# A change to a kernel

A Trainium2 kernel in Tile for eight cores. Each change is traced through the code before it is run; then its result is given, and at the end why.

## The inputs

From the reference program:

~~~python
kernel_name = 'mk_xattn_ffn_d2_seqx_r4_cdb3c2'
~~~

The reference program's inputs, by name, type and shape, before any split over the cores:

~~~text
x: bfloat16 [32, 128, 1024]
ctx_4096: bfloat16 [32, 128, 1024]
L0_ffn_W_base: bfloat16 [1024, 1024]
L0_ffn_b_base: bfloat16 [1024]
L0_ffn_W_router: bfloat16 [8, 1024]
L0_ffn_A_stack: bfloat16 [8, 16, 1024]
L0_ffn_B_stack: bfloat16 [8, 1024, 16]
L1_xattn_Wq: bfloat16 [128, 128]
L1_xattn_bq: bfloat16 [128]
L1_xattn_Wk: bfloat16 [128, 128]
L1_xattn_bk: bfloat16 [128]
L1_xattn_Wv: bfloat16 [128, 128]
L1_xattn_bv: bfloat16 [128]
L1_xattn_Wo: bfloat16 [128, 128]
L1_xattn_bo: bfloat16 [128]
L1_ffn_A: bfloat16 [4, 16, 1024]
L1_ffn_B: bfloat16 [4, 1024, 16]
L1_ffn_Wr: bfloat16 [4, 1024]
~~~

## The kernel

This version passes the check below.

~~~python
import numpy as np
import ml_dtypes
import concourse.bass as bass
import concourse.tile as tile
from concourse import mybir
from concourse.libnrt import PhysicalAddress, get_dma_mask_from_physical, logical_to_physical_core_id
F32 = mybir.dt.float32
BF = mybir.dt.bfloat16
ALU = mybir.AluOpType
ACT = mybir.ActivationFunctionType
AX = mybir.AxisListType
NB = 4
NEG = -1.0e30
def input_shard_spec():
    s = ("core_a", "core_b", "hbm")
    return {"x": (s, None, None), "ctx_4096": (s, None, None)}
def _dft_tables():
    l = np.arange(128)
    f, fi, h = np.arange(65), np.arange(1, 64), np.arange(64) + 0.5
    def c(ff):
        return np.cos(2 * np.pi * np.outer(ff, l) / 128)
    def s(ff):
        return -np.sin(2 * np.pi * np.outer(ff, l) / 128)
    def clamp(m):
        m = m.copy()
        m[:, 127] -= m.sum(1)
        return m
    w = np.full((65, 1), 2.0)
    w[0] = w[64] = 1.0
    g = np.vstack([w * c(f), 2 * s(fi)]) / 128
    go = 2 / 128 * np.vstack([c(h), s(h)])
    half = np.zeros((128, 128))
    half[127, :] = 0.5
    return [
        np.vstack([c(f), s(fi)]).T, np.vstack([s(f), c(fi)]).T,
        np.vstack([c(f), c(fi)]).T, np.vstack([s(f), -s(fi)]).T,
        clamp(np.vstack([c(h), c(h)])).T, clamp(np.vstack([s(h), -s(h)])).T,
        np.vstack([c(f), -s(fi)]).T, np.vstack([s(f), -c(fi)]).T,
        np.vstack([c(h), -s(h)]).T, np.vstack([s(h), -c(h)]).T,
        g, 0.5 * g, 0.5 * go, half, np.eye(128),
    ]
def _tables():
    dft = np.concatenate(_dft_tables(), axis=1)
    p = np.arange(128)
    h, t = p // 16, p % 16
    sel = np.zeros((128, 16, 128))
    for i in range(16):
        sel[:, i, :] = (t[:, None] == i) & (h[:, None] == p[None, :] // 16)
    key = np.arange(32)
    mask = np.where((key[None] >= t[:, None]) & (key[None] <= t[:, None] + 15), 0.0, NEG)
    hm = (h[:, None] == np.arange(8)[None]).astype(float)
    rest = np.concatenate([sel.reshape(128, -1), mask, hm], axis=1)
    return dft.astype(ml_dtypes.bfloat16), rest.astype(ml_dtypes.bfloat16)
def kernel(tc, ins, outs):
    nc = tc.nc
    out = outs[0]
    V, S, G, T = nc.vector, nc.scalar, nc.gpsimd, nc.tensor
    dft_np, rest_np = _tables()
    dft_d = nc.inline_tensor(dft_np, name="dft_tab")
    rest_d = nc.inline_tensor(rest_np, name="rest_tab")
    from contextlib import ExitStack
    es = ExitStack()
    with es:
        cst = es.enter_context(tc.tile_pool(name="cst", bufs=1))
        psA_pool = es.enter_context(tc.tile_pool(name="psA", bufs=3, space=bass.MemoryType.PSUM))
        psB_pool = es.enter_context(tc.tile_pool(name="psB", bufs=2, space=bass.MemoryType.PSUM))
        sm = es.enter_context(tc.tile_pool(name="sm", bufs=3))
        def psA():
            return psA_pool.tile([128, 1024], F32, name="psA", tag="psA")
        def psB():
            return psB_pool.tile([128, 512], F32, name="psB", tag="psB")
        def psBb():
            return psB_pool.tile([128, 1024], BF, name="psBb", tag="psB")
        xs, cs = [], []
        dft = cst.tile([128, 15 * 128], BF, name="dft")
        rest = cst.tile([128, 16 * 128 + 40], BF, name="rest")
        for b in range(NB):
            xb = cst.tile([128, 1024], BF, name=f"x{b}")
            cb = cst.tile([128, 1040], BF, name=f"c{b}")
            xs.append(xb)
            cs.append(cb)
        nc.sync.dma_start(out=xs[0][:], in_=ins["x"][0])
        nc.scalar.dma_start(out=dft[:], in_=dft_d[:])
        nc.sync.dma_start(out=cs[0][:, 8:1032], in_=ins["ctx_4096"][0])
        for b in range(1, NB):
            nc.sync.dma_start(out=xs[b][:], in_=ins["x"][b])
            nc.sync.dma_start(out=cs[b][:, 8:1032], in_=ins["ctx_4096"][b])
        for b in range(NB):
            G.memset(cs[b][:, 0:8], 0.0)
            G.memset(cs[b][:, 1032:1040], 0.0)
        MA, MC, MB, MD, MBo, MDo, ME, MF, MEo, MFo, MG, MGe, MGo, MH, ID = [
            dft[:, i * 128:(i + 1) * 128] for i in range(15)]
        NS = 1
        ptbd = [cst.tile([128, 16, 8, 4, 16], BF, name=f"ptbd{i}") for i in range(NS)]
        vz = [cst.tile([128, 16, 8, 32], BF, name=f"vz{i}") for i in range(NS)]
        for i in range(NS):
            G.memset(ptbd[i][:], 0.0)
            G.memset(vz[i][:], 0.0)
        recv = nc.dram_tensor("recv_buf", [7, NB, 128, 1024], BF)
        bqko = cst.tile([128, 3], BF, name="bqko")
        brow = cst.tile([1, 1024], BF, name="brow")
        bvraw = cst.tile([1, 128], BF, name="bvraw")
        ones = cst.tile([1, 128], BF, name="ones")
        mhalf = cst.tile([128, 1], F32, name="mhalf")
        V.memset(mhalf[:], -0.5)
        A0T = cst.tile([128, 8, 136], BF, name="A0T")
        WbT = cst.tile([128, 8, 1024], BF, name="WbT")
        B0T = cst.tile([128, 1024], BF, name="B0T")
        A1T = cst.tile([128, 8, 68], BF, name="A1T")
        B1T = cst.tile([64, 1024], BF, name="B1T")
        wT = cst.tile([128, 4, 128], BF, name="wT")
        bia = cst.tile([128, 3], F32, name="bia")
        valid = cst.tile([1, 1040], BF, name="valid")
        vexp = cst.tile([1, 64, 32], BF, name="vexp")
        hmf = cst.tile([128, 8], F32, name="hmf")
        es0 = ExitStack()
        w0 = es0.enter_context(tc.tile_pool(name="w0", bufs=1))
        A0raw = w0.tile([128, 1024], BF, name="A0raw")
        W0raw = w0.tile([8, 1024], BF, name="W0raw")
        B0raw = w0.tile([128, 8, 8, 16], BF, name="B0raw")
        A1raw = w0.tile([64, 1024], BF, name="A1raw")
        W1raw = w0.tile([4, 1024], BF, name="W1raw")
        B1raw = w0.tile([128, 8, 4, 16], BF, name="B1raw")
        Wbraw = w0.tile([128, 8, 1024], BF, name="Wbraw")
        wqkvo = w0.tile([128, 4, 128], BF, name="wqkvo")
        nc.scalar.dma_start(out=A0raw[:], in_=ins["L0_ffn_A_stack"].rearrange("e r d -> (e r) d"))
        nc.scalar.dma_start(out=W0raw[:], in_=ins["L0_ffn_W_router"][:, :])
        nc.scalar.dma_start(out=Wbraw[:], in_=ins["L0_ffn_W_base"].rearrange("(n p) d -> p n d", p=128))
        nc.scalar.dma_start(out=brow[:], in_=ins["L0_ffn_b_base"].rearrange("(a d) -> a d", a=1))
        for e in range(8):
            nc.gpsimd.dma_start(out=B0raw[:, :, e, :], in_=ins["L0_ffn_B_stack"][e].rearrange("(n p) r -> p n r", p=128))
        nc.scalar.dma_start(out=rest[:], in_=rest_d[:])
        for i, n in enumerate(["q", "k", "v", "o"]):
            nc.scalar.dma_start(out=wqkvo[:, i, :], in_=ins["L1_xattn_W" + n][:, :])
        for i, n in enumerate(["q", "k", "o"]):
            nc.scalar.dma_start(out=bqko[:, i:i + 1], in_=ins["L1_xattn_b" + n].rearrange("(d a) -> d a", a=1))
        nc.scalar.dma_start(out=bvraw[:], in_=ins["L1_xattn_bv"].rearrange("(a d) -> a d", a=1))
        nc.scalar.dma_start(out=A1raw[:], in_=ins["L1_ffn_A"].rearrange("e r d -> (e r) d"))
        nc.scalar.dma_start(out=W1raw[:], in_=ins["L1_ffn_Wr"][:, :])
        for e in range(4):
            nc.gpsimd.dma_start(out=B1raw[:, :, e, :], in_=ins["L1_ffn_B"][e].rearrange("(n p) r -> p n r", p=128))
        def windows(t):
            a = t[:, 0:1024]
            return bass.AP(a.tensor, a.offset, [list(a.ap[0]), [16, 64], [1, 32]])
        V.memset(ones[:], 1.0)
        V.memset(valid[:], 0.0)
        V.memset(valid[:, 8:1032], 1.0)
        G.tensor_copy(vexp[:], windows(valid))
        S.mul(bia[:, 0:1], bqko[:, 0:1], 0.25)
        S.copy(bia[:, 1:3], bqko[:, 1:3])
        sel = rest[:, 0:2048].rearrange("p (t c) -> p t c", t=16)
        mask = rest[:, 2048:2080]
        S.copy(hmf[:], rest[:, 2080:2088])
        def tr(ps, src, m):
            T.transpose(ps, src, ID[:m, :m])
        pst = psBb()
        for n in range(8):
            tr(pst[:, n * 128:(n + 1) * 128], A0raw[:, n * 128:(n + 1) * 128], 128)
        S.copy(A0T[:, :, 0:128], pst[:].rearrange("p (n c) -> p n c", n=8))
        pst = psBb()
        for n in range(8):
            tr(pst[:, n * 8:(n + 1) * 8], W0raw[:, n * 128:(n + 1) * 128], 8)
        S.copy(A0T[:, :, 128:136], pst[:, 0:64].rearrange("p (n c) -> p n c", n=8))
        for d in range(8):
            pst = psBb()
            for n in range(8):
                tr(pst[:, n * 128:(n + 1) * 128], Wbraw[:, n, d * 128:(d + 1) * 128], 128)
            S.copy(WbT[:, d, :], pst[:])
        pst = psBb()
        for n in range(8):
            tr(pst[:, n * 128:(n + 1) * 128], B0raw[:, n, :, :].rearrange("p e r -> p (e r)"), 128)
        S.copy(B0T[:], pst[:])
        pst = psBb()
        for n in range(4):
            tr(pst[:, n * 128:(n + 1) * 128], wqkvo[:, n, :], 128)
        S.copy(wT[:], pst[:, 0:512].rearrange("p (n c) -> p n c", n=4))
        pst = psBb()
        for n in range(8):
            tr(pst[:, n * 64:(n + 1) * 64], A1raw[:, n * 128:(n + 1) * 128], 64)
        S.copy(A1T[:, :, 0:64], pst[:, 0:512].rearrange("p (n c) -> p n c", n=8))
        pst = psBb()
        for n in range(8):
            tr(pst[:, n * 4:(n + 1) * 4], W1raw[:, n * 128:(n + 1) * 128], 4)
        S.copy(A1T[:, :, 64:68], pst[:, 0:32].rearrange("p (n c) -> p n c", n=8))
        pst = psBb()
        for n in range(8):
            tr(pst[0:64, n * 128:(n + 1) * 128], B1raw[:, n, :, :].rearrange("p e r -> p (e r)"), 128)
        S.copy(B1T[:], pst[0:64, :])
        es0.close()
        wk = es.enter_context(tc.tile_pool(name="wk", bufs=2, reuse_waits="tile"))
        w1 = es.enter_context(tc.tile_pool(name="w1", bufs=1, reuse_waits="tile"))
        def mm2(ps, lhsT, rhs, start, stop):
            for j in range(2):
                T.matmul(ps[:, j * 512:(j + 1) * 512], lhsT, rhs[:, j * 512:(j + 1) * 512], start=start, stop=stop)
        def layernorm(src, dst):
            st = sm.tile([128, 2, 6], F32, name="st")
            mv = sm.tile([128, 2], F32, name="mv")
            rs = sm.tile([128, 1], F32, name="rs")
            for j in range(2):
                V.bn_stats(out=st[:, j, :], in_=src[:, j * 512:(j + 1) * 512])
            V.bn_aggr(out=mv[:], in_=st[:])
            G.tensor_scalar(rs[:], mv[:, 1:2], 1e-5, None, ALU.add)
            G.tensor_tensor(rs[:], rs[:], mhalf[:], ALU.pow)
            V.tensor_scalar(dst, src, mv[:, 0:1], rs[:, 0:1], ALU.subtract, ALU.mult)
        def l0_attn(b):
            x, c = xs[b], cs[b][:, 8:1032]
            xn = wk.tile([128, 1024], BF, name="xn")
            layernorm(x[:], xn[:])
            sp = []
            for m in (MB, MD, MBo, MDo):
                p = psA()
                mm2(p, m, c, True, True)
                t = wk.tile([128, 1024], BF, name=f"sp{len(sp)}")
                S.copy(t[:], p[:])
                sp.append(t)
            Bt, Dt, Bo, Do = sp
            pr = []
            for m, t in ((MA, Bt), (MC, Dt)):
                p = psA()
                mm2(p, m, xn, True, True)
                q = wk.tile([128, 1024], BF, name=f"pr{len(pr)}", tag=f"pw{len(pr)}")
                V.tensor_tensor(q[:], p[:], t[:], ALU.mult)
                pr.append(q)
            cor = psA()
            for k in range(8):
                sl = slice(k * 128, (k + 1) * 128)
                T.matmul(cor[:, sl], pr[0][:, sl], MG, start=True, stop=False)
                T.matmul(cor[:, sl], pr[1][:, sl], MG, start=False, stop=True)
            top = sm.tile([128, 8, 8], F32, name="top")
            cr = wk.tile([128, 8, 128], F32, name="cr", bufs=1)
            v9 = sm.tile([128, 8], F32, name="v9")
            nv1 = sm.tile([128, 8], F32, name="nv1")
            ssum = sm.tile([128, 8], F32, name="ssum")
            rsum = sm.tile([128, 8], F32, name="rsum")
            e = wk.tile([128, 8, 128], F32, name="e", bufs=1)
            w = wk.tile([128, 8, 128], BF, name="w")
            for k in range(8):
                V.max(out=top[:, k, :], in_=cor[:, k * 128:(k + 1) * 128])
            V.tensor_scalar(nv1[:], top[:, :, 0], -1.0, None, ALU.mult)
            for k in range(8):
                S.activation(e[:, k, :], cor[:, k * 128:(k + 1) * 128], ACT.Exp, bias=nv1[:, k:k + 1])
                V.match_replace(out=cr[:, k, :], in_to_replace=top[:, k, :], in_values=cor[:, k * 128:(k + 1) * 128], imm_value=-3.0e38)
            V.tensor_reduce(v9[:], cr[:], AX.X, ALU.max)
            for k in range(8):
                V.scalar_tensor_tensor(w[:, k, :], cor[:, k * 128:(k + 1) * 128], v9[:, k:k + 1], e[:, k, :], ALU.is_ge, ALU.mult, accum_out=ssum[:, k:k + 1])
            V.reciprocal(rsum[:], ssum[:])
            wn = wk.tile([128, 8, 128], BF, name="wn")
            for k in range(8):
                V.tensor_scalar(wn[:, k, :], w[:, k, :], rsum[:, k:k + 1], None, ALU.mult)
            pt = psBb()
            for k in range(8):
                tr(pt[:, k * 128:(k + 1) * 128], wn[:, k, :], 128)
            wt = wk.tile([128, 1024], BF, name="wt")
            S.copy(wt[:], pt[:])
            prs = []
            for m, t in ((ME, Bt), (MF, Dt), (MEo, Bo), (MFo, Do)):
                p = psA()
                mm2(p, m, wt, True, True)
                q = wk.tile([128, 1024], BF, name=f"pw{len(prs)}")
                V.tensor_tensor(q[:], p[:], t[:], ALU.mult)
                prs.append(q)
            p = psA()
            mm2(p, ID, x, True, False)
            mm2(p, MH, c, False, False)
            for i, m in enumerate((MGe, MGe, MGo, MGo)):
                mm2(p, m, prs[i], False, i == 3)
            x1 = wk.tile([128, 1024], BF, name="x1")
            S.copy(x1[:], p[:])
            return x1
        def transpose_x(xn):
            pt = psBb()
            for k in range(8):
                tr(pt[:, k * 128:(k + 1) * 128], xn[:, k * 128:(k + 1) * 128], 128)
            xT = wk.tile([128, 8, 128], BF, name="xT")
            S.copy(xT[:], pt[:].rearrange("p (n c) -> p n c", n=8))
            return xT
        def moe_gate(hl, E, scale):
            nh = E * 16
            lg = sm.tile([128, 8], F32, name="lg")
            if E < 8:
                V.memset(lg[:], NEG)
            V.tensor_copy(lg[:, 0:E], hl[:, nh:nh + E])
            t8 = sm.tile([128, 8], F32, name="t8")
            V.max(out=t8[:], in_=lg[:])
            nm = sm.tile([128, 1], F32, name="nm")
            V.tensor_scalar(nm[:], t8[:, 0:1], -1.0, None, ALU.mult)
            ex = sm.tile([128, 8], F32, name="ex")
            S.activation(ex[:], lg[:], ACT.Exp, bias=nm[:, 0:1])
            g = sm.tile([128, 8], F32, name="g")
            gs = sm.tile([128, 1], F32, name="gs")
            V.scalar_tensor_tensor(g[:], lg[:], t8[:, 1:2], ex[:], ALU.is_ge, ALU.mult, accum_out=gs[:])
            gr = sm.tile([128, 1], F32, name="gr")
            V.reciprocal(gr[:], gs[:])
            V.tensor_scalar(g[:], g[:], gr[:, 0:1], scale, ALU.mult, ALU.mult)
            h = sm.tile([128, E, 16], BF, name=f"h{E}")
            V.tensor_tensor(h[:], hl[:, 0:nh].rearrange("p (e r) -> p e r", e=E), g[:, 0:E].unsqueeze(2).broadcast_to([128, E, 16]), ALU.mult)
            pt = psBb()
            tr(pt[0:nh, 0:128], h[:].rearrange("p e r -> p (e r)"), 128)
            hT = sm.tile([nh, 128], BF, name=f"hT{E}")
            V.tensor_copy(hT[:], pt[0:nh, 0:128])
            return hT
        def l0_ffn(b, x1):
            xn = wk.tile([128, 1024], BF, name="xn")
            layernorm(x1[:], xn[:])
            xT = transpose_x(xn)
            hl = psB()
            for k in range(8):
                T.matmul(hl[:, 0:136], xT[:, k, :], A0T[:, k, :], start=(k == 0), stop=(k == 7))
            hT = moe_gate(hl, 8, 2.0)
            p = psA()
            for k in range(8):
                mm2(p, xT[:, k, :], WbT[:, k, :], k == 0, False)
            mm2(p, ID, x1, False, False)
            mm2(p, ones[:], brow, False, False)
            mm2(p, hT[:], B0T, False, True)
            x2 = wk.tile([128, 1024], BF, name="x2")
            S.copy(x2[:], p[:])
            return x2
        def l1_attn(b, x2):
            cpad = cs[b]
            vzb, ptb = vz[b % NS], ptbd[b % NS]
            kp = wk.tile([128, 1040], BF, name="kp")
            G.memset(kp[:, 0:8], 0.0)
            G.memset(kp[:, 1032:1040], 0.0)
            p = psA()
            mm2(p, wT[:, 1, :], cpad[:, 8:1032], True, True)
            S.activation(kp[:, 8:1032], p[:], ACT.Identity, bias=bia[:, 1:2])
            cw = w1.tile([128, 64, 32], BF, name="cw")
            G.tensor_copy(cw[:], windows(cpad))
            for g in range(4):
                pv = psB()
                for i in range(4):
                    tl = g * 4 + i
                    o = pv[:, i * 128:(i + 1) * 128]
                    lh = cw[:, tl * 4:tl * 4 + 4, :].rearrange("p n k -> p (n k)")
                    lv = vexp[:, tl * 4:tl * 4 + 4, :].rearrange("p n k -> p (n k)")
                    T.matmul(o, lh, wT[:, 2, :], start=True, stop=False)
                    T.matmul(o, lv, bvraw[:], start=False, stop=True)
                pvr = pv[:].rearrange("p (i h two d) -> p i h two d", i=4, two=2, d=16)
                for par in range(2):
                    S.copy(vzb[:, g * 4:(g + 1) * 4, par::2, par * 16:par * 16 + 16], pvr[:, :, :, par, :])
            xn = wk.tile([128, 1024], BF, name="xn")
            layernorm(x2[:], xn[:])
            p = psA()
            mm2(p, wT[:, 0, :], xn, True, True)
            q = wk.tile([128, 1024], BF, name="q")
            S.activation(q[:], p[:], ACT.Identity, bias=bia[:, 0:1], scale=0.25)
            qb = w1.tile([128, 64, 8, 16], BF, name="qb")
            for h in range(8):
                V.tensor_scalar(qb[:, :, h, :], q[:].rearrange("p (n t) -> p n t", t=16), hmf[:, h:h + 1], None, ALU.mult)
            nm = sm.tile([128, 64], BF, name="nmx")
            P = wk.tile([128, 64, 32], BF, name="P")
            for hf in range(2):
                p = psA()
                for j in range(2):
                    for n in range(16):
                        bl = hf * 32 + j * 16 + n
                        T.matmul(p[:, j * 512 + n * 32:j * 512 + n * 32 + 32], qb[:, bl, :, :].rearrange("p h t -> p (h t)"), kp[:, bl * 16:bl * 16 + 32], start=(n == 0), stop=False, skip_group_check=True)
                    T.matmul(p[:, j * 512:(j + 1) * 512], ID, mask.unsqueeze(1).broadcast_to([128, 16, 32]), start=False, stop=False, skip_group_check=True)
                V.tensor_reduce(nm[:, hf * 32:hf * 32 + 32], p[:].rearrange("p (n k) -> p n k", k=32), AX.X, ALU.max, negate=True)
                for j in range(2):
                    o = hf * 32 + j * 16
                    T.matmul(p[:, j * 512:(j + 1) * 512], ID, nm[:, o:o + 16].unsqueeze(2).broadcast_to([128, 16, 32]), start=False, stop=True, skip_group_check=True)
                S.activation(P[:, hf * 32:hf * 32 + 32, :], p[:].rearrange("p (n k) -> p n k", k=32), ACT.Exp)
            ss = sm.tile([128, 64], F32, name="ss")
            rsb = sm.tile([128, 64], BF, name="rsb")
            V.tensor_reduce(ss[:], P[:], AX.X, ALU.add)
            V.reciprocal(ss[:], ss[:])
            V.tensor_copy(rsb[:], ss[:])
            pe = psA()
            for t in range(16):
                T.matmul(pe[:, t * 64:(t + 1) * 64], sel[:, t, :], rsb[:], start=True, stop=True)
            for hf in range(2):
                pt = psBb()
                for i in range(8):
                    tl = hf * 8 + i
                    tr(pt[:, i * 128:(i + 1) * 128], P[:, tl * 4:tl * 4 + 4, :].rearrange("p n k -> p (n k)"), 128)
                for g in range(4):
                    src = pt[32 * g:32 * g + 32, :].rearrange("p (i h t) -> p i h t", i=8, h=8)
                    dst = ptb[32 * g:32 * g + 32, hf * 8:hf * 8 + 8, :, g, :]
                    for i in range(8):
                        if g % 2 == 0:
                            V.tensor_copy(dst[:, i], src[:, i])
                        else:
                            S.copy(dst[:, i], src[:, i])
            pa = psA()
            for tl in range(16):
                for h in range(8):
                    T.matmul(pa[32 * (h // 2):32 * (h // 2) + 32, tl * 64:(tl + 1) * 64], vzb[:, tl, h, :], ptb[:, tl, h, :, :].rearrange("p g t -> p (g t)"),
                             start=(h % 2 == 0), stop=(h % 2 == 1), skip_group_check=True)
            rex = wk.tile([128, 64, 16], BF, name="rex")
            S.copy(rex[:], pe[:].rearrange("p (t n) -> p n t", t=16))
            at = wk.tile([128, 1024], BF, name="at")
            V.tensor_tensor(at[:], pa[:], rex[:].rearrange("p n t -> p (n t)"), ALU.mult)
            p = psA()
            mm2(p, wT[:, 3, :], at, True, False)
            mm2(p, ID, x2, False, True)
            x3 = wk.tile([128, 1024], BF, name="x3")
            S.activation(x3[:], p[:], ACT.Identity, bias=bia[:, 2:3])
            return x3
        def l1_ffn(b, x3):
            xn = wk.tile([128, 1024], BF, name="xn")
            layernorm(x3[:], xn[:])
            xT = transpose_x(xn)
            hl = psB()
            for k in range(8):
                T.matmul(hl[:, 0:68], xT[:, k, :], A1T[:, k, :], start=(k == 0), stop=(k == 7))
            hT = moe_gate(hl, 4, 4.0)
            p = psA()
            mm2(p, ID, x3, True, False)
            mm2(p, hT[:], B1T, False, True)
            o = wk.tile([128, 1024], BF, name="o")
            S.copy(o[:], p[:])
            return o
        def route(arm, rank):
            src = arm.logical - arm.logical % 8 + rank
            me = logical_to_physical_core_id(src, arm.node_id_4, trn_type="TRN2")
            to = logical_to_physical_core_id(src - rank, arm.node_id_4, trn_type="TRN2")
            return PhysicalAddress.from_phys(to), get_dma_mask_from_physical(me, to)
        with tc.collective(replica_groups=[list(range(8))], shared_outs=[recv[:]], sems=1) as cc:
            (rsem,) = cc.sems
            for b in range(NB):
                x1 = l0_attn(b)
                x2 = l0_ffn(b, x1)
                x3 = l1_attn(b, x2)
                o = l1_ffn(b, x3)
                nc.sync.dma_start(out=out[b], in_=o[:])
                for arm in tc.SwitchCoreId([mybir.EngineType.Pool], n=256):
                    rank = arm.logical % 8
                    if rank == 0:
                        if b == 0:
                            cc.wait_entry_barrier(synchronizes=[recv[:]])
                        continue
                    dst, msk = route(arm, rank)
                    cc.remote_dma(recv[rank - 1, b], o[:], remote_sem=rsem, pid=dst.pnc, routing_id=dst.rid, dma_engine_mask=msk)
            for arm in tc.SwitchCoreId([mybir.EngineType.Pool, mybir.EngineType.SP], n=256):
                if arm.logical % 8 == 0:
                    total = sum(bin(route(arm, r)[1]).count("1") for r in range(1, 8)) * NB
                    cc.wait_inc(rsem, total, acquire=[recv[:]])
                    for r in range(1, 8):
                        nc.sync.dma_start(out=out[r * NB:(r + 1) * NB], in_=recv[r - 1])
~~~

## The check

Each version is built for the chip and then run in the instruction-level simulator with its race detector on. The run must end, and the outputs must be finite and agree with the reference within bounds. A version can fail by a data race, a semaphore race, a deadlock, NaN or inf, wrong values, a read of memory that it has not written, or a refusal by the build. The simulator fills memory that was never written with NaN and refuses most reads of bytes that still belong to an earlier tile. Tile gives a tile its slot at its first write; tiles of one tag take their slots in the order in which the code first writes them, while other ready work may be reordered; a deadlock over slots is found when the kernel is built. The race detector takes semaphore waits and drains, with what follows from them, as order. Queue order serves between TensorE's matmuls and transposes, except in the row-tile case below; on another engine it does not order a compute instruction's write after an earlier compute instruction's read, whatever the distance. It also counts as data races, when nothing orders them, two engines on one PSUM bank and 32-partition quadrant, reads included; two matmuls from different row tiles of one tiling mode into one bank and quadrant; and two Pool instructions in which different Q7 cores both read or both write the same 16 partitions, the cores being counted from each operand's start partition. A wait on an engine's compute instruction covers its earlier compute instructions. Most reads of SBUF or PSUM bytes last written under another tensor's name are refused, padding included.

## Change 1, to the kernel above

~~~diff
--- before.py
+++ after.py
@@ -90,17 +90,22 @@
             G.memset(cs[b][:, 1032:1040], 0.0)
         MA, MC, MB, MD, MBo, MDo, ME, MF, MEo, MFo, MG, MGe, MGo, MH, ID = [
             dft[:, i * 128:(i + 1) * 128] for i in range(15)]
-        NS = 1
-        ptbd = [cst.tile([128, 16, 8, 4, 16], BF, name=f"ptbd{i}") for i in range(NS)]
+        NS = 2
+        kps = [cst.tile([128, 1040], BF, name=f"kp{i}") for i in range(NS)]
+        ptbd = [cst.tile([128, 16, 4, 128], BF, name=f"ptbd{i}") for i in range(NS)]
         vz = [cst.tile([128, 16, 8, 32], BF, name=f"vz{i}") for i in range(NS)]
         for i in range(NS):
             G.memset(ptbd[i][:], 0.0)
             G.memset(vz[i][:], 0.0)
-        recv = nc.dram_tensor("recv_buf", [7, NB, 128, 1024], BF)
+            G.memset(kps[i][:, 0:8], 0.0)
+            G.memset(kps[i][:, 1032:1040], 0.0)
+        recv = [nc.dram_tensor(f"recv_buf{b}", [8, 128, 1024], BF) for b in range(NB)]
         bqko = cst.tile([128, 3], BF, name="bqko")
         brow = cst.tile([1, 1024], BF, name="brow")
         bvraw = cst.tile([1, 128], BF, name="bvraw")
         ones = cst.tile([1, 128], BF, name="ones")
+        onec = cst.tile([128, 1], BF, name="onec")
+        V.memset(onec[:], 1.0)
         mhalf = cst.tile([128, 1], F32, name="mhalf")
         V.memset(mhalf[:], -0.5)
         A0T = cst.tile([128, 8, 136], BF, name="A0T")
@@ -110,8 +115,7 @@
         B1T = cst.tile([64, 1024], BF, name="B1T")
         wT = cst.tile([128, 4, 128], BF, name="wT")
         bia = cst.tile([128, 3], F32, name="bia")
-        valid = cst.tile([1, 1040], BF, name="valid")
-        vexp = cst.tile([1, 64, 32], BF, name="vexp")
+        vedge = cst.tile([1, 2, 4, 32], BF, name="vedge")
         hmf = cst.tile([128, 8], F32, name="hmf")
         es0 = ExitStack()
         w0 = es0.enter_context(tc.tile_pool(name="w0", bufs=1))
@@ -143,9 +147,9 @@
             a = t[:, 0:1024]
             return bass.AP(a.tensor, a.offset, [list(a.ap[0]), [16, 64], [1, 32]])
         V.memset(ones[:], 1.0)
-        V.memset(valid[:], 0.0)
-        V.memset(valid[:, 8:1032], 1.0)
-        G.tensor_copy(vexp[:], windows(valid))
+        V.memset(vedge[:], 1.0)
+        V.memset(vedge[:, 0, 0, 0:8], 0.0)
+        V.memset(vedge[:, 1, 3, 24:32], 0.0)
         S.mul(bia[:, 0:1], bqko[:, 0:1], 0.25)
         S.copy(bia[:, 1:3], bqko[:, 1:3])
         sel = rest[:, 0:2048].rearrange("p (t c) -> p t c", t=16)
@@ -244,13 +248,12 @@
             for k in range(8):
                 V.scalar_tensor_tensor(w[:, k, :], cor[:, k * 128:(k + 1) * 128], v9[:, k:k + 1], e[:, k, :], ALU.is_ge, ALU.mult, accum_out=ssum[:, k:k + 1])
             V.reciprocal(rsum[:], ssum[:])
-            wn = wk.tile([128, 8, 128], BF, name="wn")
-            for k in range(8):
-                V.tensor_scalar(wn[:, k, :], w[:, k, :], rsum[:, k:k + 1], None, ALU.mult)
+            for k in range(8):
+                V.tensor_scalar(w[:, k, :], w[:, k, :], rsum[:, k:k + 1], None, ALU.mult)
             pt = psBb()
             for k in range(8):
-                tr(pt[:, k * 128:(k + 1) * 128], wn[:, k, :], 128)
-            wt = wk.tile([128, 1024], BF, name="wt")
+                tr(pt[:, k * 128:(k + 1) * 128], w[:, k, :], 128)
+            wt = wk.tile([128, 1024], BF, name="wt", tag="w")
             S.copy(wt[:], pt[:])
             prs = []
             for m, t in ((ME, Bt), (MF, Dt), (MEo, Bo), (MFo, Do)):
@@ -264,9 +267,8 @@
             mm2(p, MH, c, False, False)
             for i, m in enumerate((MGe, MGe, MGo, MGo)):
                 mm2(p, m, prs[i], False, i == 3)
-            x1 = wk.tile([128, 1024], BF, name="x1")
-            S.copy(x1[:], p[:])
-            return x1
+            S.copy(x[:], p[:])
+            return x
         def transpose_x(xn):
             pt = psBb()
             for k in range(8):
@@ -313,15 +315,12 @@
             mm2(p, ID, x1, False, False)
             mm2(p, ones[:], brow, False, False)
             mm2(p, hT[:], B0T, False, True)
-            x2 = wk.tile([128, 1024], BF, name="x2")
-            S.copy(x2[:], p[:])
-            return x2
+            S.copy(x1[:], p[:])
+            return x1
         def l1_attn(b, x2):
             cpad = cs[b]
             vzb, ptb = vz[b % NS], ptbd[b % NS]
-            kp = wk.tile([128, 1040], BF, name="kp")
-            G.memset(kp[:, 0:8], 0.0)
-            G.memset(kp[:, 1032:1040], 0.0)
+            kp = kps[b % NS]
             p = psA()
             mm2(p, wT[:, 1, :], cpad[:, 8:1032], True, True)
             S.activation(kp[:, 8:1032], p[:], ACT.Identity, bias=bia[:, 1:2])
@@ -333,7 +332,7 @@
                     tl = g * 4 + i
                     o = pv[:, i * 128:(i + 1) * 128]
                     lh = cw[:, tl * 4:tl * 4 + 4, :].rearrange("p n k -> p (n k)")
-                    lv = vexp[:, tl * 4:tl * 4 + 4, :].rearrange("p n k -> p (n k)")
+                    lv = ones[:] if 0 < tl < 15 else vedge[:, tl // 15].rearrange("p n k -> p (n k)")
                     T.matmul(o, lh, wT[:, 2, :], start=True, stop=False)
                     T.matmul(o, lv, bvraw[:], start=False, stop=True)
                 pvr = pv[:].rearrange("p (i h two d) -> p i h two d", i=4, two=2, d=16)
@@ -347,7 +346,7 @@
             S.activation(q[:], p[:], ACT.Identity, bias=bia[:, 0:1], scale=0.25)
             qb = w1.tile([128, 64, 8, 16], BF, name="qb")
             for h in range(8):
-                V.tensor_scalar(qb[:, :, h, :], q[:].rearrange("p (n t) -> p n t", t=16), hmf[:, h:h + 1], None, ALU.mult)
+                (V if h < 5 else G).tensor_scalar(qb[:, :, h, :], q[:].rearrange("p (n t) -> p n t", t=16), hmf[:, h:h + 1], None, ALU.mult)
             nm = sm.tile([128, 64], BF, name="nmx")
             P = wk.tile([128, 64, 32], BF, name="P")
             for hf in range(2):
@@ -362,42 +361,42 @@
                     o = hf * 32 + j * 16
                     T.matmul(p[:, j * 512:(j + 1) * 512], ID, nm[:, o:o + 16].unsqueeze(2).broadcast_to([128, 16, 32]), start=False, stop=True, skip_group_check=True)
                 S.activation(P[:, hf * 32:hf * 32 + 32, :], p[:].rearrange("p (n k) -> p n k", k=32), ACT.Exp)
-            ss = sm.tile([128, 64], F32, name="ss")
-            rsb = sm.tile([128, 64], BF, name="rsb")
-            V.tensor_reduce(ss[:], P[:], AX.X, ALU.add)
-            V.reciprocal(ss[:], ss[:])
-            V.tensor_copy(rsb[:], ss[:])
-            pe = psA()
-            for t in range(16):
-                T.matmul(pe[:, t * 64:(t + 1) * 64], sel[:, t, :], rsb[:], start=True, stop=True)
             for hf in range(2):
                 pt = psBb()
                 for i in range(8):
                     tl = hf * 8 + i
                     tr(pt[:, i * 128:(i + 1) * 128], P[:, tl * 4:tl * 4 + 4, :].rearrange("p n k -> p (n k)"), 128)
                 for g in range(4):
-                    src = pt[32 * g:32 * g + 32, :].rearrange("p (i h t) -> p i h t", i=8, h=8)
-                    dst = ptb[32 * g:32 * g + 32, hf * 8:hf * 8 + 8, :, g, :]
-                    for i in range(8):
-                        if g % 2 == 0:
-                            V.tensor_copy(dst[:, i], src[:, i])
-                        else:
-                            S.copy(dst[:, i], src[:, i])
+                    src = pt[32 * g:32 * g + 32, :].rearrange("p (i c) -> p i c", i=8)
+                    dst = ptb[32 * g:32 * g + 32, hf * 8:hf * 8 + 8, g, :]
+                    if g % 2 == 0:
+                        V.tensor_copy(dst, src)
+                    else:
+                        S.copy(dst, src)
+            ss = sm.tile([128, 64], F32, name="ss")
+            rsb = sm.tile([128, 64], BF, name="rsb")
+            pss = psB()
+            for bl in range(64):
+                T.matmul(pss[:, bl:bl + 1], ptb[:, bl // 4, bl % 4, :], onec[:], start=True, stop=True)
+            V.reciprocal(ss[:], pss[:, 0:64])
+            G.tensor_copy(rsb[:], ss[:])
             pa = psA()
             for tl in range(16):
                 for h in range(8):
-                    T.matmul(pa[32 * (h // 2):32 * (h // 2) + 32, tl * 64:(tl + 1) * 64], vzb[:, tl, h, :], ptb[:, tl, h, :, :].rearrange("p g t -> p (g t)"),
+                    T.matmul(pa[32 * (h // 2):32 * (h // 2) + 32, tl * 64:(tl + 1) * 64], vzb[:, tl, h, :], ptb[:, tl, :, h * 16:(h + 1) * 16],
                              start=(h % 2 == 0), stop=(h % 2 == 1), skip_group_check=True)
+            pe = psA()
+            for t in range(16):
+                T.matmul(pe[:, t * 64:(t + 1) * 64], sel[:, t, :], rsb[:], start=True, stop=True)
             rex = wk.tile([128, 64, 16], BF, name="rex")
             S.copy(rex[:], pe[:].rearrange("p (t n) -> p n t", t=16))
-            at = wk.tile([128, 1024], BF, name="at")
+            at = wk.tile([128, 1024], BF, name="at", tag="q")
             V.tensor_tensor(at[:], pa[:], rex[:].rearrange("p n t -> p (n t)"), ALU.mult)
             p = psA()
             mm2(p, wT[:, 3, :], at, True, False)
             mm2(p, ID, x2, False, True)
-            x3 = wk.tile([128, 1024], BF, name="x3")
-            S.activation(x3[:], p[:], ACT.Identity, bias=bia[:, 2:3])
-            return x3
+            S.activation(x2[:], p[:], ACT.Identity, bias=bia[:, 2:3])
+            return x2
         def l1_ffn(b, x3):
             xn = wk.tile([128, 1024], BF, name="xn")
             layernorm(x3[:], xn[:])
@@ -417,25 +416,25 @@
             me = logical_to_physical_core_id(src, arm.node_id_4, trn_type="TRN2")
             to = logical_to_physical_core_id(src - rank, arm.node_id_4, trn_type="TRN2")
             return PhysicalAddress.from_phys(to), get_dma_mask_from_physical(me, to)
-        with tc.collective(replica_groups=[list(range(8))], shared_outs=[recv[:]], sems=1) as cc:
-            (rsem,) = cc.sems
+        outv = out.rearrange("(r b) l d -> b r l d", b=NB)
+        with tc.collective(replica_groups=[list(range(8))], shared_outs=[r[:] for r in recv], sems=NB) as cc:
             for b in range(NB):
                 x1 = l0_attn(b)
                 x2 = l0_ffn(b, x1)
                 x3 = l1_attn(b, x2)
                 o = l1_ffn(b, x3)
-                nc.sync.dma_start(out=out[b], in_=o[:])
-                for arm in tc.SwitchCoreId([mybir.EngineType.Pool], n=256):
-                    rank = arm.logical % 8
-                    if rank == 0:
-                        if b == 0:
-                            cc.wait_entry_barrier(synchronizes=[recv[:]])
-                        continue
+                if b < NB - 1:
+                    inc = cc.remote_dma_broadcast_einops(recv[b][:], o[:], remote_sem=cc.sems[b], repeat="R p f -> S R p f")
+                    cc.wait_inc(cc.sems[b], inc, acquire=[recv[b][:]])
+                    nc.sync.dma_start(out=outv[b], in_=recv[b][:])
+            b = NB - 1
+            nc.sync.dma_start(out=out[b], in_=o[:])
+            for arm in tc.SwitchCoreId([mybir.EngineType.Pool, mybir.EngineType.SP], n=256):
+                rank = arm.logical % 8
+                if rank == 0:
+                    total = sum(bin(route(arm, r)[1]).count("1") for r in range(1, 8))
+                    cc.wait_inc(cc.sems[b], total, acquire=[recv[b][:]])
+                    nc.sync.dma_start(out=outv[b, 1:8], in_=recv[b][1:8])
+                else:
                     dst, msk = route(arm, rank)
-                    cc.remote_dma(recv[rank - 1, b], o[:], remote_sem=rsem, pid=dst.pnc, routing_id=dst.rid, dma_engine_mask=msk)
-            for arm in tc.SwitchCoreId([mybir.EngineType.Pool, mybir.EngineType.SP], n=256):
-                if arm.logical % 8 == 0:
-                    total = sum(bin(route(arm, r)[1]).count("1") for r in range(1, 8)) * NB
-                    cc.wait_inc(rsem, total, acquire=[recv[:]])
-                    for r in range(1, 8):
-                        nc.sync.dma_start(out=out[r * NB:(r + 1) * NB], in_=recv[r - 1])
+                    cc.remote_dma(recv[b][rank], o[:], remote_sem=cc.sems[b], pid=dst.pnc, routing_id=dst.rid, dma_engine_mask=msk)
~~~

### Trace

1. Diff in order.
 - NS becomes 2: `ptbd` and `vz` are doubled, `kps` is new, and `ptbd` is laid out as [16, 4, 128]. `recv` becomes four DRAM tensors [8, 128, 1024]. `onec` is new.
 - `valid`/`vexp` become `vedge` [1, 2, 4, 32].
 - `wn` goes, `w` is scaled in place, `wt` joins tag "w". `x1`, `x2`, `x3` go and results return into `xs[b]`.
 - `kp` comes from `kps`. Three heads of `qb` move to Pool.
 - Row sums move from a VectorE reduce to 64 matmuls into `pss` (tag psB). `pe` moves after `pa`. `at` takes tag "q".
 - Four semaphores; broadcast for b 0..2, per-core arms for b = 3.

2. Does SBUF still fit?
 - Grown: `ptbd` +16384, `vz` +8192, `kps` +4160, `vedge` 512, about 29 KiB.
 - Removed: `vexp` 4096, `valid` 2080, and at two slots each `kp` 4160 and six 2048-byte tags (`wn`, `wt`, `x1`, `x2`, `x3`, `at`) 24576, about 34.9 KB.
 - Net change is a fall of about 5.6 KB, so space that held before holds now. PSUM is 3×2 + 2×1 = 8 banks, unchanged.

3. Do the first reads of the doubled buffers find written bytes? `ptbd[i]` and `vz[i]` are memset whole in the loop over NS, as are `kps[i][:, 0:8]` and `[:, 1032:1040]`. `S.activation(kp[:, 8:1032]...)` fills the middle before the score matmuls. For block 63 the slice is 1008:1040, inside 1040. At b = 2 slot 0 is rewritten over the same positions; Tile tracks the write against the b = 0 TensorE reads.

4. Does `vedge` equal the old windows? Window n covers columns 16n..16n+31, valid for 8..1031. Block 0 loses keys 0..7, matching `vedge[:, 0, 0, 0:8]`. Block 1 starts at 16, valid. Block 63 covers 1008..1039 and loses offsets 24..31, matching `vedge[:, 1, 3, 24:32]`. tl = 0 gives index 0, tl = 15 gives 1, and tl = 7 uses `ones`, all valid. Both lhsT forms are [1, 128].

5. In-place `w`: `V.tensor_scalar(w[:, k, :], w[:, k, :], ...)` overlaps exactly, element on element. The Trainium skill's danger with two ports is a partial overlap; here each port writes the half it reads. `rsum` depends on all eight `ssum` columns, so every w column exists. `w` was BF already and `wn` was BF, so rounding is the same. Tag "w" has two slots: w(b) in one, wt(b) in the other; w(b+1) needs the transposes of w(b), which precede wt(b). No cycle.

6. In-place x: in `l0_attn`, `S.copy(x[:], p[:])` needs p complete, and p contains `mm2(p, ID, x, ...)`, the last reader. The layernorm read of x feeds `xn`, on which p also depends, and Tile records each write-after-read besides. In `l0_ffn`, `mm2(p, ID, x1...)` precedes `S.copy(x1[:]...)`. In `l1_attn`, `mm2(p, ID, x2, False, True)` precedes the activation. Each b has its own `xs[b]`, so no other iteration sees the change.

7. `qb` on Pool: q and hmf are SBUF, q is BF, the scalar is F32 [128, 1], and the output is `qb[:, :, h, :]` in SBUF. No PSUM operand. All operands start at partition 0, so each Q7 core stays on its own sixteen. VectorE writes h 0..4 and Pool writes 5..7: disjoint bytes. The score matmul reads all h and takes waits on both.

8. Probability layout: `src` is [32, 8, 128] in pt; `dst` is `ptb[32g:32g+32, hf*8:hf*8+8, g, :]`, also [32, 8, 128]. Tile tl of P has partitions (block n, key k) after transposing, so partition group g belongs to block tl*4+g. Columns remain (h t). The rhs `ptb[:, tl, :, h*16:(h+1)*16]` is [128, 4, 16], 64 columns in (g, t) order, the old order. VectorE reads quadrants 0 and 2, ScalarE 1 and 3; Tile serialises same-bank pairs of engines anyway.

9. Row sums: for bl = 0, lhsT is `ptb[:, 0, 0, :]`, nonzero only on partitions 0..31, giving the sum over 32 keys for each (h t). bl = 37 uses tl 9, g 1; bl = 63 uses tl 15, g 3. The other partitions hold the memset zeros. Output column bl is the old `ss[:, bl]`. Do 64 `start=True` matmuls in one bank hurt each other? Each clears bits but no data, and none accumulates later, so the values stay. `V.reciprocal` reads one PSUM input and writes F32 SBUF; all sums include the exp(0) term, so none is zero. The Pool copy of `ss` to `rsb` is SBUF only.

10. Slots: psB order is pt, pt, pss; pss takes a slot after the copies of the hf 0 pt, which need nothing from pss. psA order is pa, pe, p: three slots, and pa needs only `ptb` and `vzb`. `pe` waits for `rsb`, which needs pss, not pa's release. The final p needs an older slot and `at`, which frees both. Tag "q": q, then at, two slots; q(b+1) needs the readers of q(b), which precede at(b). No cycle.

11. Output mapping: the old code put rank r at rows r*4+b. `outv` is "(r b) -> b r", the same rows. For b 0..2 the broadcast puts sender R at `recv[b][R]`, as "R p f -> S R p f" reads, self included; its internals are not printed. `cc.wait_inc(..., inc, acquire=[recv[b][:]])` precedes the DMA of all eight. For b = 3, `out[3]` is rank 0's own row; `outv[3, 1:8]` covers rows 7, 11, ..., 31, disjoint from it. Slot 0 of `recv[3]` is never read.

12. Semaphores: each b has its own, so increments of a later b cannot satisfy an earlier wait. For b = 3 seven senders each add their mask's popcount; total sums r = 1..7 without the factor NB, correct for one transfer each.

13. The removed `cc.wait_entry_barrier` on rank 0 served a core that never sent. Now every core, rank 0 included, issues the b = 0 broadcast outside any arm, inside the collective whose `shared_outs` lists all four buffers. Rank 0 touches `recv[3]` only after its wait. Whether the barrier is taken inside the broadcast is not printed; nothing printed shows it missing. The reads of `o` by the remote DMA are tracked before the slot returns at b + 2, and by then `wait_inc` stands behind.

14. Weighing: layouts, sums, edges, slots and semaphore totals agree. The riskiest access is the b = 3 remote write into `recv[3]` without a printed barrier; the earlier broadcasts by every core, each followed by `cc.wait_inc(cc.sems[b], inc, ...)`, close it. The forecast is a pass, with the remaining doubt in the broadcast helper.

Verdict before the run: it passes the check (chance of passing: 77 in 100).

### Result

The version passed the check.

## Why change 1 passed

A near version was refused by the build:

~~~text
ValueError: Not enough space for pool "w1" with 20 kb per partition, max_allocated=0 in MemoryType.SB. There was 18.1875 kb per partition left
Pool allocated at kernel.py:223
~~~

From that version to this one:

~~~diff
--- before.py
+++ after.py
@@ -254,5 +254,5 @@
             for k in range(8):
                 tr(pt[:, k * 128:(k + 1) * 128], w[:, k, :], 128)
-            wt = wk.tile([128, 1024], BF, name="wt")
+            wt = wk.tile([128, 1024], BF, name="wt", tag="w")
             S.copy(wt[:], pt[:])
             prs = []
@@ -391,5 +391,5 @@
             rex = wk.tile([128, 64, 16], BF, name="rex")
             S.copy(rex[:], pe[:].rearrange("p (t n) -> p n t", t=16))
-            at = wk.tile([128, 1024], BF, name="at")
+            at = wk.tile([128, 1024], BF, name="at", tag="q")
             V.tensor_tensor(at[:], pa[:], rex[:].rearrange("p n t -> p (n t)"), ALU.mult)
             p = psA()
~~~

The tightest printed limit is SBUF. `NS = 2` adds 16384 bytes for `ptbd`, 8192 for `vz` and 4160 for `kps`. Dropping `wn`, `x1`, `x2`, `x3`, `kp`, `valid` and `vexp` does not pay for all of it.

The near version kept own tags for `wt` and `at`. Pool "w1" needs `cw` 4096 + `qb` 16384 bytes = 20 KiB, and the message reports 18.1875 KiB left, so 1.8125 KiB was missing. `tag="w"` and `tag="q"` each remove a two-slot tag of 4096 bytes. Together they leave 26.1875 KiB, 6.1875 KiB more than "w1" takes. By this arithmetic either tag alone would fit (not run).

The sharing is safe. `wt` is written by `S.copy(wt[:], pt[:])`, whose `pt` comes from the transposes that read `w`. `at` is written long after the `qb` products have read `q`, and each tag has two slots.

The rule is that a pool must fit in the partition bytes left, which comes from the message; slots shared by tag come from Tile.

The trace in hindsight. The forecast was right. Step 2 decided it: 34912 bytes removed against 29248 added, a fall of 5664, which includes the 8192 from `wt` and `at` and leaves out the new `onec` (2 bytes before padding); steps 5 and 10 cover the shared tags.

Step 9 is false in "all sums include the exp(0) term": `nm` is BF, so the largest term is exp of a rounding residue, near 1.

Step 13 is false in "by then `wait_inc` stands behind", and step 14 in the waits that "close it". `cc.wait_inc` here executes nothing and holds later accesses of `recv[b]`, but neither `o` nor the send into `recv[3]`.

Steps 11 and 13 rest on the unprinted broadcast helper. The result settles fit and the absence of a reported race in the simulator, not how entry is ordered on a chip.

To carry over. When a change doubles constant buffers and drops or merges pool tags, add each tag as bytes times `bufs`, and check that the first write of a shared-tag tile does not need its predecessor's slot before that one's readers finish.
